# A change to a kernel

A Trainium2 kernel in raw Bass. Each change is traced through the code before it is run; then its result is given, and at the end why.

## The inputs

From the reference program:

~~~python
kernel_name = 'mk_adaln_attn_ffn_d1_seqx_r8_4dcc5e'
~~~

The reference program's inputs, by name, type and shape:

~~~text
x: float32 [2, 512, 128]
cond_1024: float32 [2, 128]
L0_cond_Wx: float32 [128, 512]
L0_cond_Wh: float32 [128, 512]
L0_cond_b: float32 [512]
L0_attn_W_qkv: float32 [128, 384]
L0_attn_b_qkv: float32 [384]
L0_attn_ln_w: float32 [128]
L0_attn_ln_b: float32 [128]
L0_cond2_W_z: float32 [128, 128]
L0_cond2_U_z: float32 [128, 128]
L0_cond2_C_z: float32 [128, 128]
L0_cond2_b_z: float32 [128]
L0_cond2_W_r: float32 [128, 128]
L0_cond2_U_r: float32 [128, 128]
L0_cond2_C_r: float32 [128, 128]
L0_cond2_b_r: float32 [128]
L0_cond2_W: float32 [128, 128]
L0_cond2_U: float32 [128, 128]
L0_cond2_C: float32 [128, 128]
L0_cond2_b: float32 [128]
L0_ffn_gate: float32 [128, 8]
L0_ffn_W1: float32 [8, 128, 256]
L0_ffn_b1: float32 [8, 256]
L0_ffn_W2: float32 [8, 256, 128]
L0_ffn_b2: float32 [8, 128]
~~~

## The kernel

This version passes the check below. Parts that the changes do not touch are left out, as marked.

~~~python
from contextlib import ExitStack
import concourse.bass as bass
from concourse import mybir
F32 = mybir.dt.float32
BF16 = mybir.dt.bfloat16
FP16 = mybir.dt.float16
ALU = mybir.AluOpType
ACT = mybir.ActivationFunctionType
AX = mybir.AxisListType
D = 128
# ... lines 11 to 16 stand in the diff
PROD_SECOND = [(1, 1), (0, 1)]
PROD_X = [(2, 0), (1, 1), (0, 2), (1, 0), (0, 1), (0, 0)]
def adaln_kernel(nc: bass.Bass, t_in, out: bass.AP):
    B, T, _ = t_in["x"].shape
    C = SPAN
    NCH = T // C
    SEG = 2 * C
    NSEG = T // SEG
    LAG = 12
    FIRST = C + LAG
# ... lines 27 to 34 stand in the diff
    NSTATE = QKV + 3 * D
    LX = NSTATE
# ... lines 37 to 39 left out
    with ExitStack() as ctx:
        def sb(name, shape, dt=F32):
            return ctx.enter_context(nc.sbuf_tensor(name, shape, dt))
        def pb(name, shape=(128, 512)):
            return ctx.enter_context(nc.psum_tensor(name, list(shape), F32))
        def sem(name):
            return ctx.enter_context(nc.semaphore(name))
# ... lines 47 to 55 left out
        ident = sb("ident", [128, 128])
# ... lines 57 to 76 left out
        gru_hf = sb("gru_hf", [128, SEG + 1, 3 * B])
# ... lines 78 to 92 left out
        centred = sb("centred", [R, D])
        xln = sb("xln", [R, D])
# ... lines 95 to 118 stand in the diff
        p_a = pb("p_a")
        p_b = pb("p_b")
        lstm_pre = [p[:, 0:C * 4 * B].rearrange("p (t g b) -> p t g b", g=4, b=B) for p in p_lstm]
        r_pre = [p[:, 0:R].rearrange("p (t b) -> p t b", b=B) for p in p_r]
# ... lines 123 to 131 stand in the diff
        small_in = sem("small_in")
        SMALL = 8
# ... lines 134 to 140 stand in the diff
        ident_ready = sem("ident_ready")
        batch_rows_ready = sem("batch_rows_ready")
# ... lines 143 to 154 left out
        def seg_sem(name):
            seg_sems.append(sem(name))
            return seg_sems[-1]
# ... lines 158 to 167 left out
        gru_hf_ready = seg_sem("gru_hf_ready")
# ... lines 169 to 195 left out
        x2_split = seg_sem("x2_split")
        x2p_ready = seg_sem("x2p_ready")
# ... lines 198 to 219 stand in the diff
        def seg_end(eng, n):
            eng.drain().then_inc(seg_done, 1)
            eng.wait_ge(seg_go, n + 1)
            eng.sem_inc(seg_entered, 1)
        def lstm_place(i):
            return i // C, i % C
        def gru_place(i):
            t = i - C - LAG + SEG
            return t // C % 2, t % C
        def before(i):
            return i if i else SEG
        def attentions(first, last):
# ... lines 232 to 237 stand in the diff
                sp.dma_start(dst, src).then_inc(s, 16)
            load(wall[:, LX:LX + 4 * D], t_in["L0_cond_Wx"], lstm_w_in)
            load(wall[:, LH:LH + 4 * D], t_in["L0_cond_Wh"], lstm_w_in)
            load(wall[:, QKV:QKV + 3 * D], t_in["L0_attn_W_qkv"], rest_w_in)
            for g, n in enumerate(("L0_cond2_U_r", "L0_cond2_U_z", "L0_cond2_U")):
                load(wall[:, GH + g * D:GH + (g + 1) * D], t_in[n], rest_w_in)
            for g, n in enumerate(("L0_cond2_W_r", "L0_cond2_W_z", "L0_cond2_W")):
                load(wall[:, GX + g * D:GX + (g + 1) * D], t_in[n], rest_w_in)
            load(gate_w[:, :], t_in["L0_ffn_gate"], ffn_in)
            load(w1[:, :, :], t_in["L0_ffn_W1"].rearrange("e d h -> d e h"), ffn_in)
            load(w2[:, :, :, :], t_in["L0_ffn_W2"].rearrange("e (k p) d -> p e k d", p=128), ffn_in)
            sp.dma_start(b1[:, :, :], t_in["L0_ffn_b1"].rearrange("e (k p) -> p e k", p=128),
                         allow_slow_non_contiguous=True).then_inc(ffn_in, 16)
            load(b2[:, :], t_in["L0_ffn_b2"], ffn_in)
            def end_segment(n):
                sp.wait_ge(seg_done, 4 * (n + 1))
                sp.sem_inc(seg_clearing, 1)
                sp.sem_clear(range(seg_sems[0].num, seg_sems[-1].num + 1))
                sp.drain().then_inc(seg_go, 1)
# ... lines 257 to 278 stand in the diff
            pool.memset(batch_rows[:, :, :], 0.0).then_inc(pool_step, 1)
            pool.memset(onehot[:, :, :], 0.0).then_inc(pool_step, 1)
            pool.wait_ge(pool_step, 3)
            pool.affine_select(out=ident[:, :], in_=ident[:, :], compare_op=ALU.not_equal, fill=1.0, base=0,
                               pattern=[[-1, 128]], channel_multiplier=1).then_inc(ident_ready, 1)
            pool.affine_select(out=batch_rows[:, :, :], in_=batch_rows[:, :, :], compare_op=ALU.not_equal, fill=1.0,
                               base=0, pattern=[[0, 2 * C], [-1, B]], channel_multiplier=1).then_inc(batch_rows_ready, 1)
            for q in range(3):
                pool.affine_select(out=onehot[:, :, :], in_=onehot[:, :, :], compare_op=ALU.not_equal, fill=1.0,
                                   base=-32 * q, pattern=[[0, C], [-1, B]], channel_multiplier=1).then_inc(pool_step, 1)
# ... lines 289 to 292 left out
            for p in range(PARTS_H):
                pool.memset(lstm_h[p][:, SEG, :], 0.0)
# ... lines 295 to 300 stand in the diff
            pool.memset(g_add[:, :], 0.0).then_inc(pool_step, 1)
            pool.wait_ge(pool_step, 7)
            pool.memset(g_add[:, 0:3 * B:3], HSCALE).then_inc(consts_ready, 1)
# ... lines 304 to 309 left out
            def segment(n, first, last):
                atts = attentions(first, last)
                def residual(k):
                    if k:
                        pool.wait_ge(x2_ready, k)
                    pool.tensor_tensor(xln[:, :], xrows[:, bass.ds(2 * n + atts[k][1], 1), :].rearrange("r n d -> r (n d)"),
                                       lnb[:, :], ALU.add).then_inc(xln_ready, 1)
                    pool.wait_ge(xln_ready, k + 1)
                def next_inputs(k):
                    if k:
                        pool.wait_ge(lstm_in_used, k)
                    pool.tensor_copy(xchunk[:, :, :], xTparts[:, :, bass.ds((2 * n + 1 + k) * R, R)]).then_inc(xchunk_ready, 1)
                def inv_std(k):
# ... lines 323 to 349 stand in the diff
            pool.wait_ge(mask_ready, 2)
            pool.wait_ge(first_pre, 1)
            segment(0, True, False)
# ... lines 353 to 358 stand in the diff
                act.dma_start(xrows[b:R:B, :, :], t_in["x"][b].rearrange("(n t) d -> t n d", t=C)).then_inc(x_in, 16)
            act.dma_start(condT[:, :], t_in["cond_1024"].rearrange("b d -> d b"),
                          allow_slow_non_contiguous=True).then_inc(cond_in, 16)
            for g, n in enumerate(("L0_cond2_C_r", "L0_cond2_C_z", "L0_cond2_C")):
# ... lines 363 to 368 left out
            for g, n in enumerate(("L0_cond2_b_r", "L0_cond2_b_z", "L0_cond2_b")):
# ... lines 370 to 376 left out
            assert n_small == SMALL
            def query(k):
                act.wait_ge(q_pre_ready, k)
                act.activation(qT[:, :], p_a[:, 0:R], ACT.Identity, bias=bqk[:, 0:1]).then_inc(q_ready, 1)
            def move_keys(k):
                act.wait_ge(s_pre_ready, k)
                act.activation(kT[:, 0:R], kT[:, R:2 * R], ACT.Copy).then_inc(keys_moved, 1)
            def move_values(k):
# ... lines 385 to 397 stand in the diff
                        act.wait_ge(gru_r_pre_ready, s)
                        act.activation(g_r[:, :], r_pre[c][:, t, :], ACT.Sigmoid).then_inc(gru_r_ready, 1)
                        act.wait_ge(gru_z_pre_ready, s)
                        act.activation(g_zc[:, :], zc_pre[c][:, t, 0, :], ACT.Sigmoid, scale=-1.0).then_inc(gru_zc_ready, 1)
                        act.activation(g_mul[:, 1:3 * B:3], zc_pre[c][:, t, 0, :], ACT.Sigmoid).then_inc(gru_z_ready, 1)
                    if not last:
# ... lines 404 to 406 left out
                        act.activation(l_gates[:, 0:6 * B:2], p_lstm[c][:, j:j + 3 * B], ACT.Sigmoid).then_inc(lstm_sig_ready, 1)
                        act.activation(l_g[:, 1:2 * B:2], p_lstm[c][:, j + 3 * B:j + 4 * B], ACT.Tanh).then_inc(lstm_g_ready, 1)
                    if i in steps:
                        c, t = gru_place(i)
                        act.wait_ge(gru_c_pre_ready, s)
                        act.activation(g_mul[:, 2:3 * B:3], zc_pre[c][:, t, 1, :], ACT.Tanh).then_inc(gru_t_ready, 1)
# ... lines 413 to 438 stand in the diff
                n[0] += 1
                ins.then_inc(dve_step, 1)
                dve.wait_ge(dve_step, n[0])
            def split3(parts, src, rest, scale=None):
                if scale is None:
                    link(dve.tensor_copy(parts[0], src))
                    link(dve.tensor_tensor(rest, src, parts[0], ALU.subtract))
                else:
                    link(dve.tensor_scalar(parts[0], src, scale, None, ALU.mult))
                    link(dve.scalar_tensor_tensor(out=rest, in0=src, scalar=scale, in1=parts[0],
                                                  op0=ALU.mult, op1=ALU.subtract))
                link(dve.tensor_copy(parts[1], rest))
                return dve.tensor_tensor(parts[2], rest, parts[1], ALU.subtract)
# ... lines 452 to 458 stand in the diff
                dve.wait_ge(xT_pre, (h + 1) * (HALF // R))
                ins = split3([xTparts[:, p, h * HALF:(h + 1) * HALF] for p in range(3)], xT_bank[h][:, :],
                             xrest[:, h * HALF:(h + 1) * HALF])
                link(ins)
            link(dve.tensor_copy(xchunk[:, :, :], xTparts[:, :, 0:R]))
            dve.sem_inc(xT_ready, 1)
            split_w(LH, LH + 4 * D, 1.0 / HSCALE).then_inc(lstm_w_ready, 1)
            dve.wait_ge(small_in, 16 * SMALL)
            dve.wait_ge(vz_pre, 1)
            link(dve.tensor_copy(bias_sum[:, 0:4 * D], bias_in[:, 0:4 * D]))
            link(dve.tensor_tensor(bias_sum[:, 4 * D:7 * D], p_vz[0:B, 0:3 * D], bias_in[:, 4 * D:7 * D], ALU.add))
            link(dve.tensor_copy(bias_p[:, :], bias_sum[:, :]))
            link(dve.tensor_copy(bias_rows[0:B, :], bias_p[:, :]))
            link(dve.tensor_tensor(bias_rest[:, :], bias_sum[:, :], bias_p[:, :], ALU.subtract))
            link(dve.tensor_copy(bias_p[:, :], bias_rest[:, :]))
            link(dve.tensor_copy(bias_rows[32:32 + B, :], bias_p[:, :]))
            dve.tensor_tensor(bias_rows[64:64 + B, :], bias_rest[:, :], bias_p[:, :], ALU.subtract).then_inc(bias_ready, 1)
            dve.wait_ge(same_pre, 1)
            dve.tensor_scalar(mask[:, :], p_same[:, 0:R], SCORE_SCALE, None, ALU.mult).then_inc(mask_same, 1)
            dve.wait_ge(rest_w_in, 16 * 7)
            link(split_w(GH, NSTATE, 1.0 / HSCALE))
# ... lines 480 to 484 left out
            def gru_gates(i, s):
                h = h_of(gru_hf, before(i))
                dve.wait_ge(gru_r_ready, s)
                dve.tensor_tensor(g_rh[0][:, :], g_r[:, :], h, ALU.mult).then_inc(gru_rh1_ready, 1)
                dve.tensor_tensor(g_rhf[:, :], g_r[:, :], h, ALU.mult).then_inc(gru_rhf_ready, 1)
                dve.wait_ge(gru_zc_ready, s)
                dve.tensor_tensor(g_add[:, 2:3 * B:3], g_zc[:, :], h, ALU.mult)
# ... lines 492 to 499 stand in the diff
                dve.tensor_tensor_scan(gru_hf[:, i + 1, :], g_mul[:, :], g_add[:, :], 0.0,
                                       ALU.mult, ALU.add).then_inc(gru_hf_ready, 1)
                dve.wait_ge(gru_hf_ready, s)
                dve.tensor_tensor(gru_h2[:, i + 1, :], h_of(gru_hf, i + 1), h_of(gru_h1, i + 1),
                                  ALU.subtract).then_inc(gru_h2_ready, 1)
            def lstm_cell(i):
                dve.wait_ge(lstm_sig_ready, i + 1)
                dve.tensor_tensor(l_gates[:, 1:2 * B:2], l_gates[:, 2 * B:4 * B:2], l_c[:, 1:2 * B:2],
                                  ALU.mult).then_inc(lstm_fc_ready, 1)
                dve.wait_ge(lstm_fc_ready, i + 1)
                dve.wait_ge(lstm_g_ready, i + 1)
                dve.tensor_tensor_scan(l_c[:, :], l_g[:, :], l_gates[:, 0:2 * B], 0.0,
                                       ALU.mult, ALU.add).then_inc(lstm_c_ready, 1)
            def lstm_state(i):
                o = l_gates[:, 4 * B:6 * B:2]
                dve.wait_ge(lstm_tc_ready, i + 1)
                dve.scalar_tensor_tensor(out=lstm_h[0][:, i + 1, :], in0=o, scalar=HSCALE, in1=l_tc[:, :],
                                         op0=ALU.mult, op1=ALU.mult).then_inc(lstm_h1_ready, 1)
                dve.scalar_tensor_tensor(out=lstm_hf[:, i % 2, :], in0=o, scalar=HSCALE, in1=l_tc[:, :],
                                         op0=ALU.mult, op1=ALU.mult).then_inc(lstm_hf_ready, 1)
                dve.wait_ge(lstm_hf_ready, i + 1)
                dve.tensor_tensor(lstm_h[1][:, i + 1, :], lstm_hf[:, i % 2, :], lstm_h[0][:, i + 1, :],
                                  ALU.subtract).then_inc(lstm_h2_ready, 1)
            def keys(k, saved):
# ... lines 524 to 526 left out
                dve.tensor_scalar(kT[:, R:2 * R], p_b[:, 0:R], bqk[:, 1:2], None, ALU.add).then_inc(k_ready, 1)
            def values(k, saved):
# ... lines 529 to 531 left out
                dve.tensor_tensor(vrows[R:2 * R, :], p_a[R:2 * R, 0:D], bv[R:2 * R, :], ALU.add).then_inc(v_ready, 1)
            def masked_scores(k, saved):
                dve.wait_ge(s_pre_ready, k)
                dve.tensor_tensor(sT[:, :], p_b[:, 0:R], mask[:, :], ALU.mult).then_inc(s_ready, 1)
            def ln_stats(k, saved):
                dve.wait_ge(o_ready, k)
                dve.bn_stats(stats[:, :], p_b[0:R, 0:D]).then_inc(ln_step, 1)
# ... lines 539 to 541 left out
            def ln_centre(k, saved):
                dve.wait_ge(ln_step, 3 * k - 1)
                dve.tensor_scalar(var_eps[:, :], aggr[:, 1:2], LN_EPS, None, ALU.add).then_inc(var_ready, 1)
                dve.scalar_tensor_tensor(out=centred[:, :], in0=p_b[0:R, 0:D], scalar=aggr[:, 0:1], in1=lnw[:, :],
                                         op0=ALU.subtract, op1=ALU.mult).then_inc(ln_step, 1)
            def residual(k, saved):
                dve.wait_ge(ln_step, 3 * k)
                dve.wait_ge(rstd_ready, k)
                dve.wait_ge(xln_ready, k)
                if saved is not None:
                    dve.wait_ge(x2_saved, saved)
                dve.scalar_tensor_tensor(out=x2rows[:, :], in0=centred[:, :], scalar=rstd[:, 0:1], in1=xln[:, :],
                                         op0=ALU.mult, op1=ALU.add).then_inc(x2_ready, 1)
            def split_a(k, saved):
                dve.wait_ge(x2T_ready, k)
                dve.tensor_copy(x2parts[0][:, :], p_a[:, 0:R]).then_inc(x2p_ready, 1)
            def split_b(k, saved):
                dve.wait_ge(x2p_ready, 3 * k - 2)
                dve.tensor_tensor(x2rest[:, :], p_a[:, 0:R], x2parts[0][:, :], ALU.subtract).then_inc(x2_split, 1)
# ... lines 561 to 563 left out
            def split_d(k, saved):
                dve.wait_ge(x2p_ready, 3 * k - 1)
# ... lines 566 to 579 stand in the diff
                        lstm_cell(i)
                    if i in steps:
# ... lines 582 to 636 stand in the diff
                return pe.matmul(out_, lhsT, rhs, start=start, stop=True, skip_group_check=True)
            def by_step(x):
                return x.rearrange("p (t b) -> p t b", b=B)
            def lstm_from_x(c, g):
                mm(lstm_pre[c][:, :, g, :], bias_rows[:, g * D:(g + 1) * D], onehot[:, :, :], start=(g == 0))
                for a, b in PROD_X:
                    ins = mm(lstm_pre[c][:, :, g, :], w(a, LX + g * D), by_step(xchunk[:, b, :]))
                return ins
# ... lines 645 to 648 left out
            for n in range(NCH):
                h, j = n * R // HALF, n * R % HALF
                pe.transpose(xT_bank[h][:, j:j + R], xrows[:, n, :], ident[0:R, 0:R]).then_inc(xT_pre, 1)
            pe.wait_ge(cond_in, 16 * 4)
            mm(p_vz[0:B, 0:3 * D], condT[:, :], cw[:, :], start=True).then_inc(vz_pre, 1)
            pe.wait_ge(batch_rows_ready, 1)
            batches = batch_rows[:, :, :].rearrange("p t b -> p (t b)")
            mm(p_same[:, 0:R], batches, batches[:, 0:R], start=True).then_inc(same_pre, 1)
# ... lines 657 to 662 left out
            for g in range(4):
                ins = mm(lstm_pre[0][:, 0, g, :], wall[:, LH + g * D:LH + (g + 1) * D], condT[:, :])
            ins.then_inc(first_pre, 1)
            pe.wait_ge(rest_w_ready, 1)
            def lstm_products(i, pairs):
                c, t = lstm_place(i)
                for g in range(4):
                    for a, b in pairs:
                        ins = mm(lstm_pre[c][:, t, g, :], w(a, LH + g * D), lstm_h[b][:, before(i), :])
                return ins
            def gru_products(i, g, pairs):
                c, t = gru_place(i)
                h = [gru_h1[:, before(i), 2:3 * B:3], gru_h2[:, before(i), :]] if g < 2 else [x[:, :] for x in g_rh]
                for a, b in pairs:
                    ins = mm(gru_outs(c)[g][:, t, :], w(a, GH + g * D), h[b])
                return ins
            pairs = PROD_FIRST + PROD_SECOND
            def states(c):
# ... lines 681 to 686 stand in the diff
                    ins.then_inc(done, 1)
            def values(k, c):
                pe.wait_ge(q_ready, k)
                for m, (a, b) in enumerate(pairs):
                    ins = mm(p_a[R:2 * R, 0:D], states(c)[b], w(a, QKV + 2 * D), start=(m == 0))
                ins.then_inc(v_pre_ready, 1)
            def scores(k, c):
                pe.wait_ge(k_ready, k)
                mm(p_b[:, 0:R], kT[:, :], qT[:, :], start=True).then_inc(s_pre_ready, 1)
            def output(k, c):
                pe.wait_ge(s_ready, k)
                pe.wait_ge(v_ready, k)
                mm(p_b[0:R, 0:D], sT[:, :], vrows[:, :], start=True).then_inc(o_ready, 1)
            def columns(k, c):
                pe.wait_ge(x2_ready, k)
                pe.transpose(p_a[:, 0:R], x2rows[:, :], ident[0:R, 0:R]).then_inc(x2T_ready, 1)
            def gru_from_x(part):
                def piece(k, c):
                    outs = gru_outs(c % 2)
                    if part == 0:
                        for g in range(3):
                            mm(outs[g], bias_rows[:, (4 + g) * D:(5 + g) * D], onehot[:, :, :], start=(g < 2))
                    pe.wait_ge(x2p_ready, 3 * (k - 1) + part + 1)
                    for g in range(3):
                        for a in range(3 - part):
                            mm(outs[g], w(a, GX + g * D), by_step(x2parts[part][:, :]))
# ... lines 713 to 722 stand in the diff
                        if s:
# ... lines 724 to 730 left out
                    if not last:
# ... lines 732 to 737 left out
                    if i in steps:
# ... lines 739 to 742 left out
                        gru_products(i, 2, PROD_SECOND).then_inc(gru_c_pre_ready, 1)
# ... lines 744 to 797 stand in the diff
        "L0_cond2_C", "L0_cond2_b", "L0_ffn_gate", "L0_ffn_W1", "L0_ffn_b1", "L0_ffn_W2", "L0_ffn_b2"]
def kernel(**inputs):
# ... lines 800 to 805 left out
    for name in _INS:
        a = _np.ascontiguousarray(inputs[name])
        arrays[f"in_{name}"] = a
        t_in[name] = nc.dram_tensor(f"in_{name}", a.shape, _mybir.dt.from_np(a.dtype), kind="ExternalInput").ap()
    out = nc.dram_tensor("out_0", inputs["x"].shape, _mybir.dt.float32, kind="ExternalOutput").ap()
# ... lines 811 to 813 left out
~~~

## The check

Each version is built for the chip and then run in the instruction-level simulator with its race detector on. The run must end, and the outputs must be finite and agree with the reference within bounds. A version can fail by a data race, a semaphore race, a deadlock, NaN or inf, wrong values, a read of memory that it has not written, or a refusal by the build. The simulator fills memory that was never written with NaN and refuses most reads of bytes that still belong to an earlier tile.

## Change 1, to the kernel above

~~~diff
--- before.py
+++ after.py
@@ -11,6 +11,7 @@
 SPAN = 32
 LN_EPS = 1e-5
 NE, HID = 8, 256
+EULER = 2.718281828459045
 HSCALE = 4096.0
 PARTS_W, PARTS_H = 3, 2
 PROD_FIRST = [(2, 0), (1, 0), (0, 0)]
@@ -27,8 +28,10 @@
     R = C * B
     TOK = T * B
     NT = TOK // 128
+    TILE = 128 // B
     KH = HID // 128
     HALF = 512
+    assert TILE == SEG and KH == 2
     LH = 0
     GH = LH + 4 * D
     QKV = GH + 3 * D
@@ -95,24 +98,30 @@
         x2rows = sb("x2rows", [R, D])
         x2parts = [sb(f"x2parts{p}", [128, R], BF16) for p in range(3)]
         x2rest = sb("x2rest", [128, R])
-        hist = sb("hist", [128, LAG * B + TOK])
-        hT = hist[:, LAG * B:]
+        gathered = sb("gathered", [128, TILE, B])
+        tile_h = sb("tile_h", [128, 128])
         gate_w = sb("gate_w", [128, NE])
         w1 = sb("w1", [128, NE, HID])
         w2 = sb("w2", [128, NE, KH, D])
         b1 = sb("b1", [128, NE, KH])
         b2 = sb("b2", [NE, D])
-        logits = sb("logits", [128, NT, NE])
-        top = sb("top", [128, NT, 8])
-        raw_gate = sb("raw_gate", [128, NT, NE])
-        struck = sb("struck", [128, NT, NE])
-        gates = sb("gates", [128, NT, NE])
-        row_a = sb("row_a", [128, NT])
-        row_b = sb("row_b", [128, NT])
-        gates_T = sb("gates_T", [NE, TOK])
-        hidden = sb("hidden", [128, 2, KH, TOK])
-        acc = sb("acc", [128, NT, D])
-        x2_dram = nc.dram_tensor("x2_scratch", [TOK, D], F32, kind="Internal").ap()
+        logits = sb("logits", [128, NE])
+        largest = sb("largest", [128, 8])
+        expo = sb("expo", [128, NE])
+        euler = sb("euler", [128, NE])
+        exps = sb("exps", [128, NE])
+        probs = sb("probs", [128, NE])
+        top = sb("top", [128, 8])
+        struck = sb("struck", [128, NE])
+        chosen = sb("chosen", [128, NE])
+        row_sum = sb("row_sum", [128, 1])
+        row_inv = sb("row_inv", [128, 1])
+        gates = sb("gates", [128, NE])
+        gates_T = sb("gates_T", [NE, 128])
+        hidden = sb("hidden", [128, KH, 128])
+        tail_hidden = sb("tail_hidden", [128, NE, KH, 128])
+        acc = sb("acc", [128, D])
+        x2all = sb("x2all", [128, NT + 1, D])
         p_lstm = [pb(f"p_lstm{c}") for c in range(2)]
         p_r = [pb(f"p_r{c}") for c in range(2)]
         p_zc = [pb(f"p_zc{c}") for c in range(2)]
@@ -123,9 +132,10 @@
         zc_pre = [p[:, 0:2 * R].rearrange("p (t g b) -> p t g b", g=2, b=B) for p in p_zc]
         xT_bank = [p_a, p_b]
         p_vz, p_same = p_r[1], p_zc[1]
-        hid_bank = p_lstm + p_r
-        eo_bank = p_zc
-        gT_bank = [p_a, p_b]
+        def expert_banks(last):
+            return (p_lstm[0], p_lstm[1]) if last else (p_a, p_b)
+        tail_banks = p_lstm + p_r
+        tail_out_banks = p_zc
         lstm_w_in = sem("lstm_w_in")
         rest_w_in = sem("rest_w_in")
         cond_in = sem("cond_in")
@@ -134,7 +144,6 @@
         x_in = sem("x_in")
         ffn_in = sem("ffn_in")
         x2_saved = sem("x2_saved")
-        x2_back = sem("x2_back")
         stored = sem("stored")
         pool_step = sem("pool_step")
         dve_step = sem("dve_step")
@@ -198,22 +207,32 @@
         keys_moved = seg_sem("keys_moved")
         values_moved = seg_sem("values_moved")
         lstm_in_used = seg_sem("lstm_in_used")
-        hist_saved = seg_sem("hist_saved")
+        tile_moved = seg_sem("tile_moved")
+        gathering = seg_sem("gathering")
+        logits_ready = seg_sem("logits_ready")
+        gate_step = seg_sem("gate_step")
+        exps_ready = seg_sem("exps_ready")
+        gT_pre = seg_sem("gT_pre")
+        gT_ready = seg_sem("gT_ready")
+        hid_pre = seg_sem("hid_pre")
+        hid_ready = seg_sem("hid_ready")
+        eo_pre = seg_sem("eo_pre")
+        acc_in = seg_sem("acc_in")
+        acc_ready = seg_sem("acc_ready")
+        acc_saved = seg_sem("acc_saved")
         seg_done = sem("seg_done")
         seg_clearing = sem("seg_clearing")
         seg_entered = sem("seg_entered")
         seg_go = sem("seg_go")
-        logits_pre = sem("logits_pre")
-        f_dve = sem("f_dve")
-        exp_ready = sem("exp_ready")
-        gates_ready = sem("gates_ready")
-        gT_pre = sem("gT_pre")
-        gT_ready = sem("gT_ready")
-        acc0_pre = sem("acc0_pre")
-        hid_pre = sem("hid_pre")
-        hid_ready = sem("hid_ready")
-        eo_pre = sem("eo_pre")
-        acc_ready = sem("acc_ready")
+        tail_logits_ready = sem("tail_logits_ready")
+        tail_gate_step = sem("tail_gate_step")
+        tail_exps_ready = sem("tail_exps_ready")
+        tail_gT_pre = sem("tail_gT_pre")
+        tail_gT_ready = sem("tail_gT_ready")
+        tail_hid_pre = sem("tail_hid_pre")
+        tail_hid_ready = sem("tail_hid_ready")
+        tail_eo_pre = sem("tail_eo_pre")
+        tail_acc_ready = sem("tail_acc_ready")
         block = ctx.enter_context(nc.Block())
         def w(part, col):
             return wparts[:, part, col:col + D]
@@ -232,6 +251,19 @@
             return [(C, 0)] if first else [(0, -1)] if last else [(0, -1), (C, 0)]
         def gru_steps(first, last):
             return range(FIRST, SEG) if first else range(C + LAG) if last else range(SEG)
+        def expert_work(first, last):
+            if first:
+                return {}
+            work = [("gates", 0, 0), ("bias", 0, 0)]
+            for e in range(NE):
+                work += [("hidden", e, j) for j in range(KH)] + [("out", e, j) for j in range(KH)]
+            if last:
+                steps = range(1, C + LAG)
+            else:
+                steps = list(range(LAG, C)) + [C + LAG] + list(range(C + LAG + 2, SEG))
+            return dict(zip(steps, work))
+        LOGITS = C + LAG + 1
+        GATE_STEPS = {i: j for j, i in enumerate([LOGITS + 1, LOGITS + 2, LOGITS + 3] + list(range(LOGITS + 5, LOGITS + 16)))}
         @block.sync
         def _(sp):
             def load(dst, src, s):
@@ -257,22 +289,32 @@
             def save_x2(n, first, last):
                 for k, (_, c) in enumerate(attentions(first, last)):
                     sp.wait_ge(x2_ready, k + 1)
-                    sp.dma_start(x2_dram[bass.ds((2 * n + c) * R, R), :], x2rows[:, :]).then_inc(x2_saved, 16)
+                    half = c % 2 * R
+                    sp.dma_start(x2all[half:half + R, bass.ds(n + 1 + c, 1), :].rearrange("r n d -> r (n d)"),
+                                 x2rows[:, :]).then_inc(x2_saved, 16)
+            def slot(n):
+                return x2all[:, bass.ds(n - 1, 1), :].rearrange("r n d -> r (n d)")
             save_x2(0, True, False)
             end_segment(0)
             with sp.Fori(1, NSEG) as n:
+                sp.wait_ge(x2_saved, 16 * (2 * n - 1))
+                sp.dma_start(acc[:, :], slot(n)).then_inc(acc_in, 16)
                 save_x2(n, False, False)
+                sp.wait_ge(acc_ready, NE + 1)
+                sp.dma_start(slot(n), acc[:, :]).then_inc(acc_saved, 16)
+                sp.wait_ge(acc_saved, 16)
                 end_segment(n)
             save_x2(NSEG, False, True)
-            sp.wait_ge(x2_saved, 16 * NCH)
-            sp.dma_start(acc[:, :, :], x2_dram.rearrange("(k p) d -> p k d", p=128)).then_inc(x2_back, 16)
-            end_segment(NSEG)
-            steps = 128 // B
-            for k in range(NT):
-                sp.wait_ge(acc_ready, NE * NT + k + 1)
+            def store(lo, hi):
                 for b in range(B):
-                    sp.dma_start(out[b, k * steps:(k + 1) * steps, :], acc[b:128:B, k, :]).then_inc(stored, 16)
-            sp.wait_ge(stored, 16 * NT * B)
+                    sp.dma_start(out[b, lo * TILE:hi * TILE, :].rearrange("(k t) d -> t k d", t=TILE),
+                                 x2all[b:128:B, lo + 1:hi + 1, :]).then_inc(stored, 16)
+            store(0, NT - 2)
+            sp.wait_ge(acc_ready, NE + 1)
+            store(NT - 2, NT - 1)
+            sp.wait_ge(tail_acc_ready, NE + 1)
+            store(NT - 1, NT)
+            sp.wait_ge(stored, 16 * 3 * B)
         @block.gpsimd
         def _(pool):
             pool.memset(ident[:, :], 0.0).then_inc(pool_step, 1)
@@ -295,6 +337,10 @@
             for h in (gru_h1, gru_hf, gru_h2):
                 pool.memset(h[:, 0:FIRST + 1, :], 0.0)
             pool.memset(xTparts[:, :, TOK:], 0.0)
+            pool.memset(gathered[:, :, :], 0.0)
+            pool.memset(x2all[:, 0, :], 0.0)
+            pool.memset(gates[:, :], 0.0)
+            pool.memset(euler[:, :], EULER)
             pool.memset(l_c[:, :], 0.0)
             pool.memset(l_g[:, :], 0.0)
             pool.memset(g_mul[:, :], 0.0)
@@ -323,27 +369,31 @@
                     pool.wait_ge(var_ready, k + 1)
                     pool.tensor_tensor(rstd[:, :], var_eps[:, :], neghalf[:, :], ALU.pow).then_inc(rstd_ready, 1)
                     pool.wait_ge(rstd_ready, k + 1)
-                def keep_states(lo, hi, token):
-                    pool.tensor_copy(hist[:, bass.ds((token + LAG) * B, (hi - lo) * B)].rearrange("p (t b) -> p t b", b=B),
-                                     gru_hf[:, lo + 1:hi + 1, 2:3 * B:3]).then_inc(hist_saved, 1)
+                def gather(lo, hi, step):
+                    pool.tensor_copy(gathered[:, step:step + hi - lo, :], gru_hf[:, lo + 1:hi + 1, 2:3 * B:3]).then_inc(gathering, 1)
                 if not first:
-                    keep_states(C, SEG, (n - 1) * SEG - LAG)
+                    pool.tensor_copy(tile_h[:, :], gathered[:, :, :].rearrange("p t b -> p (t b)")).then_inc(tile_moved, 1)
+                    pool.wait_ge(tile_moved, 1)
+                    gather(FIRST, SEG, 0)
                 if not last:
                     next_inputs(0)
                 residual(0)
                 inv_std(0)
                 if not last:
-                    if not first:
-                        pool.wait_ge(gru_hf_ready, C)
-                        keep_states(0, C, n * SEG - LAG - C)
+                    next_inputs(1)
+                if not first:
+                    pool.wait_ge(gru_hf_ready, C)
+                    gather(0, C, SEG - FIRST)
+                    if not last:
                         residual(1)
-                    next_inputs(1)
-                    if not first:
                         inv_std(1)
-                else:
                     pool.wait_ge(gru_hf_ready, C + LAG)
-                    keep_states(0, C + LAG, n * SEG - LAG - C)
-                seg_end(pool, n)
+                    gather(C, C + LAG, SEG - LAG)
+                if not first and not last:
+                    pool.wait_ge(gate_step, 3)
+                    pool.tensor_tensor(exps[:, :], euler[:, :], expo[:, :], ALU.pow).then_inc(exps_ready, 1)
+                if not last:
+                    seg_end(pool, n)
             pool.wait_ge(x_in, 16 * B)
             pool.wait_ge(small_in, 16 * SMALL)
             pool.wait_ge(xT_ready, 1)
@@ -353,6 +403,8 @@
             with pool.Fori(1, NSEG) as n:
                 segment(n, False, False)
             segment(NSEG, False, True)
+            pool.wait_ge(tail_gate_step, 3)
+            pool.tensor_tensor(exps[:, :], euler[:, :], expo[:, :], ALU.pow).then_inc(tail_exps_ready, 1)
         @block.scalar
         def _(act):
             for b in range(B):
@@ -385,13 +437,21 @@
                 act.wait_ge(o_ready, k)
                 act.activation(vrows[0:R, :], vrows[R:2 * R, :], ACT.Copy).then_inc(values_moved, 1)
             side = {1: query, 4: move_keys, 5: move_values}
+            def relu(e, j, last):
+                act.wait_ge(hid_pre, KH * e + j + 1)
+                act.activation(hidden[:, j, :], expert_banks(last)[0][:, 0:128], ACT.Relu, bias=b1[:, e, j:j + 1],
+                               scale=1.0 / HSCALE).then_inc(hid_ready, 1)
             def segment(n, first, last):
                 steps = gru_steps(first, last)
                 starts = [a for a, _ in attentions(first, last)]
+                work = expert_work(first, last)
                 for i in range(C + LAG if last else SEG):
                     for k, a in enumerate(starts):
                         if i - a in side:
                             side[i - a](k + 1)
+                    what, e, j = work.get(i - 1, ("", 0, 0))
+                    if what == "hidden":
+                        relu(e, j, last)
                     if i in steps:
                         s = i - steps[0] + 1
                         c, t = gru_place(i)
@@ -413,26 +473,19 @@
                     if not last:
                         act.wait_ge(lstm_c_ready, i + 1)
                         act.activation(l_tc[:, :], l_c[:, 1:2 * B:2], ACT.Tanh).then_inc(lstm_tc_ready, 1)
-                seg_end(act, n)
+                if not last:
+                    seg_end(act, n)
             act.wait_ge(consts_ready, 1)
             act.wait_ge(small_in, 16 * SMALL)
             segment(0, True, False)
+            act.wait_ge(ffn_in, 16 * 5)
             with act.Fori(1, NSEG) as n:
                 segment(n, False, False)
             segment(NSEG, False, True)
-            act.wait_ge(ffn_in, 16 * 5)
-            act.wait_ge(f_dve, 3)
-            act.activation(logits[:, :, :], logits[:, :, :], ACT.Exp, scale=1.0 / HSCALE).then_inc(exp_ready, 1)
-            i = 0
-            for e in range(NE):
-                for k in range(KH):
-                    for h in range(TOK // HALF):
-                        act.wait_ge(hid_pre, i + 1)
-                        if e >= 2:
-                            act.wait_ge(eo_pre, (e - 1) * NT)
-                        act.activation(hidden[:, e % 2, k, h * HALF:(h + 1) * HALF], hid_bank[i % 4][:, :], ACT.Relu,
-                                       bias=b1[:, e, k:k + 1], scale=1.0 / HSCALE).then_inc(hid_ready, 1)
-                        i += 1
+            for i in range(KH * NE):
+                act.wait_ge(tail_hid_pre, i + 1)
+                act.activation(tail_hidden[:, i // KH, i % KH, :], tail_banks[i % 4][:, 0:128], ACT.Relu,
+                               bias=b1[:, i // KH, i % KH:i % KH + 1], scale=1.0 / HSCALE).then_inc(tail_hid_ready, 1)
         @block.vector
         def _(dve):
             def link(ins, n=[0]):
@@ -452,7 +505,7 @@
             def split_w(lo, hi, scale=None):
                 return split3([wparts[:, p, lo:hi] for p in range(3)], wall[:, lo:hi], wrest[:, lo:hi], scale)
             link(dve.memset(bias_rows[:, :], 0.0))
-            link(dve.memset(top[:, :, :], -1.0))
+            link(dve.memset(top[:, :], -1.0))
             dve.wait_ge(lstm_w_in, 32)
             split_w(LX, LX + 4 * D).then_inc(lstm_w_ready, 1)
             for h in range(TOK // HALF):
@@ -492,8 +545,8 @@
                 dve.wait_ge(gru_rhf_ready, s)
                 dve.tensor_tensor(g_rh[1][:, :], g_rhf[:, :], g_rh[0][:, :], ALU.subtract).then_inc(gru_rh2_ready, 1)
             def gru_state(i, s, kept):
-                if kept and i == C:
-                    dve.wait_ge(hist_saved, 1)
+                if kept and i == FIRST:
+                    dve.wait_ge(gathering, 1)
                 dve.wait_ge(gru_t_ready, s)
                 dve.tensor_tensor_scan(gru_h1[:, i + 1, :], g_mul[:, :], g_add[:, :], 0.0,
                                        ALU.mult, ALU.add).then_inc(gru_h1_ready, 1)
@@ -566,14 +619,65 @@
                 dve.tensor_tensor(x2parts[2][:, :], x2rest[:, :], x2parts[1][:, :], ALU.subtract).then_inc(x2p_ready, 1)
             side = {1: [keys], 2: [values], 3: [masked_scores], 4: [ln_stats], 5: [ln_variance], 6: [ln_centre],
                     7: [residual], 8: [split_a], 9: [split_b, split_c], 10: [split_d]}
+            def gate_operations(bank):
+                return [
+                    lambda: dve.tensor_copy(logits[:, :], bank[:, 0:NE]),
+                    lambda: dve.max(largest[:, :], logits[:, :]),
+                    lambda: dve.tensor_scalar(expo[:, :], logits[:, :], largest[:, 0:1], 1.0 / HSCALE,
+                                              ALU.subtract, ALU.mult),
+                    lambda: dve.tensor_reduce(row_sum[:, :], exps[:, :], AX.X, ALU.add),
+                    lambda: dve.reciprocal(row_inv[:, :], row_sum[:, :]),
+                    lambda: dve.tensor_scalar(probs[:, :], exps[:, :], row_inv[:, 0:1], None, ALU.mult),
+                    lambda: dve.max(largest[:, :], probs[:, :]),
+                    lambda: dve.tensor_copy(top[:, 0:2], largest[:, 0:2]),
+                    lambda: dve.match_replace(struck[:, :], top[:, :], probs[:, :], -2.0),
+                    lambda: dve.scalar_tensor_tensor(out=chosen[:, :], in0=struck[:, :], scalar=0.0, in1=probs[:, :],
+                                                     op0=ALU.is_lt, op1=ALU.mult),
+                    lambda: dve.tensor_reduce(row_sum[:, :], chosen[:, :], AX.X, ALU.add),
+                    lambda: dve.tensor_scalar(row_sum[:, :], row_sum[:, :], 1e-12, None, ALU.max),
+                    lambda: dve.reciprocal(row_inv[:, :], row_sum[:, :]),
+                    lambda: dve.tensor_scalar(gates[:, :], chosen[:, :], row_inv[:, 0:1], None, ALU.mult),
+                ]
+            gate_ops = gate_operations(p_a)
+            def next_gates(j):
+                if j == 0:
+                    dve.wait_ge(logits_ready, 1)
+                elif j == 3:
+                    dve.wait_ge(exps_ready, 1)
+                else:
+                    dve.wait_ge(gate_step, j)
+                gate_ops[j]().then_inc(gate_step, 1)
+            def expert_sums(what, e, j, last):
+                bank_h, bank_e = expert_banks(last)
+                total = x2all[:, NT - 1, :] if last else acc[:, :]
+                if what == "gates":
+                    dve.wait_ge(gT_pre, 1)
+                    dve.tensor_copy(gates_T[:, :], bank_h[0:NE, 0:128]).then_inc(gT_ready, 1)
+                elif what == "bias":
+                    dve.wait_ge(eo_pre, 1)
+                    if last:
+                        dve.wait_ge(x2_saved, 16 * (NCH - 1))
+                    else:
+                        dve.wait_ge(acc_in, 16)
+                    dve.tensor_tensor(total, bank_e[:, 0:D], total, ALU.add).then_inc(acc_ready, 1)
+                elif what == "out" and j == KH - 1:
+                    dve.wait_ge(eo_pre, e + 2)
+                    dve.wait_ge(acc_ready, e + 1)
+                    dve.scalar_tensor_tensor(out=total, in0=bank_e[:, 0:D], scalar=gates[:, e:e + 1], in1=total,
+                                             op0=ALU.mult, op1=ALU.add).then_inc(acc_ready, 1)
             def segment(n, first, last):
                 steps = gru_steps(first, last)
                 atts = attentions(first, last)
                 kept = not first
+                work = expert_work(first, last)
                 for i in range(C + LAG if last else SEG):
                     for k, (a, c) in enumerate(atts):
                         for piece in side.get(i - a, []):
                             piece(k + 1, None if first else 16 * (2 * n + c))
+                    if i - 1 in work:
+                        expert_sums(*work[i - 1], last)
+                    if not first and not last and i in GATE_STEPS:
+                        next_gates(GATE_STEPS[i])
                     if i in steps:
                         gru_gates(i, i - steps[0] + 1)
                     if not last:
@@ -582,55 +686,30 @@
                         gru_state(i, i - steps[0] + 1, kept)
                     if not last:
                         lstm_state(i)
-                seg_end(dve, n)
+                if not last:
+                    seg_end(dve, n)
             segment(0, True, False)
             with dve.Fori(1, NSEG) as n:
                 segment(n, False, False)
             segment(NSEG, False, True)
-            lg = p_a[:, 0:NT * NE].rearrange("p (k e) -> p k e", e=NE)
-            def over_experts(x):
-                return x[:, :].unsqueeze(2).broadcast_to([128, NT, NE])
-            def fstep(ins, n=[0]):
-                n[0] += 1
-                ins.then_inc(f_dve, 1)
-                dve.wait_ge(f_dve, n[0])
-            dve.wait_ge(logits_pre, 1)
-            fstep(dve.tensor_copy(raw_gate[:, :, :], lg))
-            fstep(dve.tensor_reduce(row_a[:, :], raw_gate[:, :, :], AX.X, ALU.max))
-            fstep(dve.tensor_tensor(logits[:, :, :], raw_gate[:, :, :], over_experts(row_a), ALU.subtract))
-            dve.wait_ge(exp_ready, 1)
-            fstep(dve.tensor_reduce(row_a[:, :], logits[:, :, :], AX.X, ALU.add))
-            fstep(dve.reciprocal(row_b[:, :], row_a[:, :]))
-            fstep(dve.tensor_tensor(raw_gate[:, :, :], logits[:, :, :], over_experts(row_b), ALU.mult))
-            for k in range(NT):
-                ins = dve.max(logits[:, k, :], raw_gate[:, k, :])
-            fstep(ins)
-            fstep(dve.tensor_copy(top[:, :, 0:2], logits[:, :, 0:2]))
-            for k in range(NT):
-                ins = dve.match_replace(struck[:, k, :], top[:, k, :], raw_gate[:, k, :], -2.0)
-            fstep(ins)
-            fstep(dve.scalar_tensor_tensor(out=gates[:, :, :], in0=struck[:, :, :], scalar=0.0, in1=raw_gate[:, :, :],
-                                           op0=ALU.is_lt, op1=ALU.mult))
-            fstep(dve.tensor_reduce(row_a[:, :], gates[:, :, :], AX.X, ALU.add))
-            fstep(dve.tensor_scalar(row_a[:, :], row_a[:, :], 1e-12, None, ALU.max))
-            fstep(dve.reciprocal(row_b[:, :], row_a[:, :]))
-            dve.tensor_tensor(gates[:, :, :], gates[:, :, :], over_experts(row_b), ALU.mult).then_inc(gates_ready, 1)
-            for h in range(TOK // HALF):
-                dve.wait_ge(gT_pre, h + 1)
-                dve.tensor_copy(gates_T[:, h * HALF:(h + 1) * HALF], gT_bank[h][0:NE, :]).then_inc(gT_ready, 1)
-            dve.wait_ge(x2_back, 16)
-            for k in range(NT):
-                dve.wait_ge(acc0_pre, k // 4 * 4 + 4)
-                dve.tensor_tensor(acc[:, k, :], eo_bank[k // 4][:, k % 4 * D:(k % 4 + 1) * D], acc[:, k, :],
-                                  ALU.add).then_inc(acc_ready, 1)
-            dve.wait_ge(gates_ready, 1)
+            dve.wait_ge(tail_logits_ready, 1)
+            for j, operation in enumerate(gate_operations(tail_out_banks[1])):
+                if j == 3:
+                    dve.wait_ge(tail_exps_ready, 1)
+                elif j:
+                    dve.wait_ge(tail_gate_step, j)
+                operation().then_inc(tail_gate_step, 1)
+            dve.wait_ge(tail_gT_pre, 1)
+            dve.tensor_copy(gates_T[:, :], p_a[0:NE, 0:128]).then_inc(tail_gT_ready, 1)
+            dve.wait_ge(x2_saved, 16 * NCH)
+            dve.wait_ge(tail_eo_pre, 1)
+            last_tile = x2all[:, NT, :]
+            dve.tensor_tensor(last_tile, p_b[:, 0:D], last_tile, ALU.add).then_inc(tail_acc_ready, 1)
             for e in range(NE):
-                for k in range(NT):
-                    dve.wait_ge(eo_pre, e * NT + k // 4 * 4 + 4)
-                    dve.wait_ge(acc_ready, e * NT + k + 1)
-                    dve.scalar_tensor_tensor(out=acc[:, k, :], in0=eo_bank[k // 4][:, k % 4 * D:(k % 4 + 1) * D],
-                                             scalar=gates[:, k, e:e + 1], in1=acc[:, k, :],
-                                             op0=ALU.mult, op1=ALU.add).then_inc(acc_ready, 1)
+                dve.wait_ge(tail_eo_pre, e + 2)
+                dve.wait_ge(tail_acc_ready, e + 1)
+                dve.scalar_tensor_tensor(out=last_tile, in0=tail_out_banks[e % 2][:, 0:D], scalar=gates[:, e:e + 1],
+                                         in1=last_tile, op0=ALU.mult, op1=ALU.add).then_inc(tail_acc_ready, 1)
         @block.tensor
         def _(pe):
             def mm(out_, lhsT, rhs, start=False):
@@ -681,6 +760,10 @@
                 lo = 1 if c == 0 else 1 + C
                 return [lstm_h[p][:, lo:lo + C, :].rearrange("p t b -> p (t b)") for p in range(PARTS_H)]
             def queries_keys(k, c):
+                if k == 2:
+                    pe.wait_ge(hid_ready, sum(1 for i, x in expert_work(False, False).items() if i < C and x[0] == "hidden"))
+                    pe.wait_ge(acc_ready, 1 + sum(1 for i, x in expert_work(False, False).items()
+                                                  if i < C and x[0] == "out" and x[2] == KH - 1))
                 for j, (out_, done) in enumerate(((p_a, q_pre_ready), (p_b, k_pre_ready))):
                     for m, (a, b) in enumerate(pairs):
                         ins = mm(out_[:, 0:R], w(a, QKV + j * D), states(c)[b], start=(m == 0))
@@ -713,10 +796,33 @@
                 return piece
             side = {0: queries_keys, 1: values, 2: scores, 3: output, 7: columns, 8: gru_from_x(0), 9: gru_from_x(1),
                     10: gru_from_x(2)}
-            AHEAD = 16
+            AHEAD = [4, 5, 6, 11]
+            def experts(what, e, j, last, logits_before):
+                bank_h, bank_e = expert_banks(last)
+                if what == "gates":
+                    pe.transpose(bank_h[0:NE, 0:128], gates[:, :], ident[:, :]).then_inc(gT_pre, 1)
+                elif what == "bias":
+                    pe.wait_ge(gT_ready, 1)
+                    mm(bank_e[:, 0:D], gates_T[:, :], b2[:, :], start=True).then_inc(eo_pre, 1)
+                elif what == "hidden":
+                    if e or j:
+                        pe.wait_ge(hid_ready, KH * e + j)
+                    else:
+                        pe.wait_ge(tile_moved, 1)
+                    if logits_before:
+                        pe.wait_ge(gate_step, 1)
+                    mm(bank_h[:, 0:128], w1[:, e, j * 128:(j + 1) * 128], tile_h[:, :], start=True).then_inc(hid_pre, 1)
+                elif what == "out":
+                    if j == 0:
+                        pe.wait_ge(hid_ready, KH * (e + 1))
+                        pe.wait_ge(acc_ready, e + 1)
+                    ins = mm(bank_e[:, 0:D], hidden[:, j, :], w2[:, e, j, :], start=(j == 0))
+                    if j == KH - 1:
+                        ins.then_inc(eo_pre, 1)
             def segment(n, first, last):
                 steps = gru_steps(first, last)
                 atts = attentions(first, last)
+                work = expert_work(first, last)
                 for i in range(C + LAG if last else SEG):
                     s = i - steps[0]
                     if i in steps:
@@ -744,54 +850,46 @@
                     for k, (a, c) in enumerate(atts):
                         if i - a in side:
                             side[i - a](k + 1, c)
-                    if not last and AHEAD <= i % C < AHEAD + 4:
-                        k, g = i // C + 1, i % C - AHEAD
+                    if i in work:
+                        experts(*work[i], last, not last and i > LOGITS)
+                    if not first and not last and i == LOGITS:
+                        pe.wait_ge(gathering, 3)
+                        mm(p_a[:, 0:NE], gathered[:, :, :].rearrange("p t b -> p (t b)"), gate_w[:, :],
+                           start=True).then_inc(logits_ready, 1)
+                    if not last and i % C in AHEAD:
+                        k, g = i // C + 1, AHEAD.index(i % C)
                         pe.wait_ge(xchunk_ready, k)
                         ins = lstm_from_x(k % 2, g)
                         if g == 3:
                             ins.then_inc(lstm_in_used, 1)
-                seg_end(pe, n)
+                if not last:
+                    seg_end(pe, n)
             segment(0, True, False)
+            pe.wait_ge(ffn_in, 16 * 5)
             with pe.Fori(1, NSEG) as n:
                 segment(n, False, False)
             segment(NSEG, False, True)
-            pe.wait_ge(ffn_in, 16 * 5)
-            for k in range(NT):
-                ins = mm(p_a[:, k * NE:(k + 1) * NE], hT[:, k * 128:(k + 1) * 128], gate_w[:, :], start=(k == 0))
-            ins.then_inc(logits_pre, 1)
-            def hidden_rows(e):
-                i = e * KH * (TOK // HALF)
-                for k in range(KH):
-                    for h in range(TOK // HALF):
-                        if i >= 4:
-                            pe.wait_ge(hid_ready, i - 3)
-                        mm(hid_bank[i % 4][:, :], w1[:, e, k * 128:(k + 1) * 128], hT[:, h * HALF:(h + 1) * HALF],
-                           start=True).then_inc(hid_pre, 1)
-                        i += 1
-            def expert_out(e):
-                pe.wait_ge(hid_ready, (e + 1) * KH * (TOK // HALF))
-                for k in range(NT):
-                    if k % 4 == 0:
-                        pe.wait_ge(acc_ready, e * NT + k + 4)
-                    for j in range(KH):
-                        ins = mm(eo_bank[k // 4][:, k % 4 * D:(k % 4 + 1) * D], hidden[:, e % 2, j, k * 128:(k + 1) * 128],
-                                 w2[:, e, j, :], start=(k % 4 == 0 and j == 0))
-                    ins.then_inc(eo_pre, 1)
-            hidden_rows(0)
-            pe.wait_ge(gates_ready, 1)
-            for k in range(NT):
-                h, j = divmod(k * 128, HALF)
-                ins = pe.transpose(gT_bank[h][0:NE, j:j + 128], gates[:, k, :], ident[:, :])
-                if k % 4 == 3:
-                    ins.then_inc(gT_pre, 1)
-            for k in range(NT):
-                pe.wait_ge(gT_ready, k // 4 + 1)
-                mm(eo_bank[k // 4][:, k % 4 * D:(k % 4 + 1) * D], gates_T[:, k * 128:(k + 1) * 128], b2[:, :],
-                   start=(k % 4 == 0)).then_inc(acc0_pre, 1)
+            rows = gathered[:, :, :].rearrange("p t b -> p (t b)")
+            def tail_rows(i):
+                if i >= 4:
+                    pe.wait_ge(tail_hid_ready, i - 3)
+                mm(tail_banks[i % 4][:, 0:128], w1[:, i // KH, i % KH * 128:(i % KH + 1) * 128], rows,
+                   start=True).then_inc(tail_hid_pre, 1)
+            pe.wait_ge(gathering, 3)
+            mm(tail_out_banks[1][:, 0:NE], rows, gate_w[:, :], start=True).then_inc(tail_logits_ready, 1)
+            for i in range(KH * NE):
+                tail_rows(i)
+            pe.wait_ge(tail_gate_step, 14)
+            pe.transpose(p_a[0:NE, 0:128], gates[:, :], ident[:, :]).then_inc(tail_gT_pre, 1)
+            pe.wait_ge(tail_gT_ready, 1)
+            mm(p_b[:, 0:D], gates_T[:, :], b2[:, :], start=True).then_inc(tail_eo_pre, 1)
             for e in range(NE):
-                if e + 1 < NE:
-                    hidden_rows(e + 1)
-                expert_out(e)
+                pe.wait_ge(tail_hid_ready, KH * (e + 1))
+                if e >= 2:
+                    pe.wait_ge(tail_acc_ready, e)
+                for j in range(KH):
+                    ins = mm(tail_out_banks[e % 2][:, 0:D], tail_hidden[:, e, j, :], w2[:, e, j, :], start=(j == 0))
+                ins.then_inc(tail_eo_pre, 1)
 _INS = ["x", "cond_1024", "L0_cond_Wx", "L0_cond_Wh", "L0_cond_b", "L0_attn_W_qkv", "L0_attn_b_qkv",
         "L0_attn_ln_w", "L0_attn_ln_b", "L0_cond2_W_z", "L0_cond2_U_z", "L0_cond2_C_z", "L0_cond2_b_z",
         "L0_cond2_W_r", "L0_cond2_U_r", "L0_cond2_C_r", "L0_cond2_b_r", "L0_cond2_W", "L0_cond2_U",
~~~

### Trace

1. The diff, in order.
- Constants: `EULER`, `TILE`, and the assertion `TILE == SEG and KH == 2`.
- SBUF: `hist`, the batched gate buffers, the large `hidden` and the DRAM scratch go; `gathered`, `tile_h`, per-tile gate buffers, `tail_hidden` and `x2all` come.
- PSUM: experts use `p_a`/`p_b` in the loop and `p_lstm` in the last segment; the tail uses `p_lstm + p_r` and `p_zc`.
- Semaphores: new segment and tail sets; `x2_back` and `hist_saved` go.
- `expert_work`, `LOGITS`, `GATE_STEPS`: the new schedule.
- SP: x2 goes to `x2all`, `acc` in and out, three stores.
- Pool: four memsets, `gather` for `keep_states`, `next_inputs(1)` placed anew, `pow` for the exponential.
- ACT: `relu` in the loop and in the tail.
- DVE: gate operations and `expert_sums`.
- PE: waits in `queries_keys`, `experts`, logits, `AHEAD = [4, 5, 6, 11]`, the tail.

2. Shapes. `TILE == SEG` with `SEG` = 64 gives B = 2 and R = 64. The two `xT_bank` halves of 512 columns fit TOK = 1024, so T = 512, NSEG = 8, NCH = 16, NT = 8. `hist` (about 4 KiB), `acc` (4 KiB), `gates_T` (4 KiB) and `hidden` (16 KiB) shrink or leave. `tail_hidden` takes 8 KiB and `x2all` 4.5 KiB. Space falls.

3. Does the schedule cover all the work? There are 2 + 8·4 = 34 items. Middle steps are 12..31, 44, 46..63, which is 39 places. Expert 4 has hidden at 30 and 31 and out at 44 and 46; expert 7 ends at 58. The last segment has 43 places. `GATE_STEPS` is 46, 47, 48 and 50..60, fourteen for fourteen operations. The counts agree.

4. Tile alignment. In segment n, `gather(FIRST, SEG, 0)` fills positions 0..19, `gather(0, C, 20)` fills 20..51, and `gather(C, C+LAG, 52)` fills 52..63. Segment 1 treats zeros: `gathered`, `gates` and `x2all[:, 0, :]` are memset. `save_x2` puts chunk 2n-1 in slot n, upper half, and chunk 2n in slot n+1, lower half. Segment n then works on slot n-1, the last on slot 7, the tail on slot 8. The stores read slots 1..6, 7 and 8. These match.

5. Do expert and attention work collide in `p_a`/`p_b`? At step 32 `queries_keys` waits `hid_ready` 10 (five experts, two each) and `acc_ready` 5 (bias plus four). Before step 12, `gru_from_x(1)` has waited for `x2parts[1]`, which needs the last read of `p_a`. `experts` waits `gate_step` 1 after the logits before it reuses `p_a`. For `p_b`, out 44 starts the group and out 46 adds, with only `p_a` written between. The Trainium skill's PSUM page says two engines on one bank and quadrant at once collide; these waits separate them.

6. SP counts. Before segment n, 2n-1 saves exist, matching `16 * (2 * n - 1)`. `acc_ready` reaches NE + 1 = 9. `acc_saved` is waited before `end_segment` clears. Stores are 3·2, matching `16 * 3 * B`. This closes.

7. Pool against PE in the middle segments. Pool runs the tile copy, `gather`, `next_inputs(0)`, `residual(0)`, `inv_std(0)`, `next_inputs(1)`. PE step 4 waits `xchunk_ready` 1. `inv_std(0)` needs `var_ready` 1, given by `ln_centre` at DVE step 0+6. PE step 36 waits `xchunk_ready` 2, after `lstm_in_used` 1 at step 11. DVE step 6 does not depend on PE step 36. The middle segments proceed.

8. Can the same Pool order serve segment 0? There `attentions` returns `[(C, 0)]`, so the only attention starts at 32. Pool runs `next_inputs(0)` (`xchunk_ready` = 1), `residual(0)`, then `inv_std(0)` with `pool.wait_ge(var_ready, k + 1)`, value 1. `var_ready` comes only from `ln_centre`, key 6 of DVE's `side`, so at i = 32 + 6 = 38. Only after that does Pool reach `next_inputs(1)`, which brings `xchunk_ready` to 2.

9. PE in segment 0. For i % C in `[4, 5, 6, 11]` with `not last`, i = 36 gives k = 36 // 32 + 1 = 2, hence `pe.wait_ge(xchunk_ready, 2)`. The removed `AHEAD = 16` put this at i = 48, beyond 38; now it precedes 38. PE stops at the end of step 36 until Pool passes `inv_std(0)`.

10. Can DVE reach step 38 with PE stopped at 36? `output` at PE step 35 is already issued, so `ln_stats` at 36 and `ln_variance` at 37 can run. But between them and step 38 stands `lstm_cell(37)`, with `dve.wait_ge(lstm_sig_ready, 38)`. ACT makes that from `p_lstm[1]` at lstm step 37, whose recurrent products read `lstm_h[b][:, before(37), :]`, written by `lstm_state(36)`. PE issues `lstm_products(37, …)` in its iteration 37, which it does not enter. PE's and ACT's own lstm lines are left out, yet those products take the state of step 36 and PE's program is stopped.

11. Could a queue overtake? The PSUM page says the VectorE and ScalarE queues are strict FIFO and that matmuls start and complete in program order; `ln_centre` cannot pass `lstm_cell(37)`. No other line increments `xchunk_ready`: the initial `xchunk` copy by DVE signals `xT_ready` instead. The cycle is PE 36 → `xchunk_ready` 2 → Pool `inv_std(0)` → `var_ready` 1 → DVE 38 → lstm 37 → PE 37. It involves no timing.

12. The tail, briefly: `tail_gate_step` 14, `tail_hid_ready` i-3 for four banks and `tail_acc_ready` e for two output banks are consistent. It lies beyond segment 0.

13. Weighing: the cycle in segment 0 holds on every schedule and comes before any expert work. The forecast is a hang during the first segment, with PE, Pool, DVE and ACT waiting on one another.

Verdict before the run: it deadlocks (chance of passing: 4 in 100).

### Result

The version deadlocked.

~~~text
DeadlockException: Deadlock detected!
simulate(): machine quiescent with 54 timeline(s) still parked — deadlock:
  core 0 I-191: parked on SemWait { wait: SyncWait { sync_type: semaphore, id: 157, ant_name: Some("var_ready"), wait_mode: sem_ge_imm, wait_value: Some(1), wait_reg: None }, receive_overhead_ns: 35 }
  core 0 I-2429: parked on SemWait { wait: SyncWait { sync_type: semaphore, id: 127, ant_name: Some("lstm_sig_ready"), wait_mode: sem_ge_imm, wait_value: Some(38), wait_reg: None }, receive_overhead_ns: 7 }
  core 0 I-489: parked on SemWait { wait: SyncWait { sync_type: semaphore, id: 126, ant_name: Some("lstm_pre_ready"), wait_mode: sem_ge_imm, wait_value: Some(38), wait_reg: None }, receive_overhead_ns: 8 }
[cut]
~~~

## Trying a fix

Steps 8 to 11 found this. The parked `var_ready` wait for 1 is Pool's `inv_std(0)`; `lstm_sig_ready` 38 is `lstm_cell(37)` before DVE's `ln_centre`. Segment 0 needs `next_inputs(1)` before `inv_std(0)`, but middle segments, whose PE step 7 needs `x2_ready`, must keep it afterwards.

~~~diff
--- before.py
+++ after.py
@@ -378,7 +378,9 @@
                 if not last:
                     next_inputs(0)
+                if first:
+                    next_inputs(1)
                 residual(0)
                 inv_std(0)
-                if not last:
+                if not first and not last:
                     next_inputs(1)
                 if not first:
~~~

In segment 0 the second copy now waits only for `lstm_in_used` 1 from PE step 11, so `xchunk_ready` 2 no longer depends on `var_ready`, and `residual(0)` and `inv_std(0)` still precede their use at step 39. Counts and space stay the same. The remaining risk is a fault in the expert schedule or the tail, which no run has yet reached; recounting its banks and waits found none. Chance of passing: 82 in 100.

The patched version passed the check.

The pass confirms that the cycle in segment 0 is gone and that the expert schedule and the tail run on to correct outputs; the patched version was not run on a chip. The patch cures the fault and keeps the whole change. In segment 0 Pool's `residual(0)` now stands behind the second copy and its wait for `lstm_in_used` 1; its result is first used at step 39.

## Why change 1 failed

The rule comes from the code: a queue that runs in order must not hold, in front of an increment, a wait that is met only after another queue has used that increment. `AHEAD = 16` protected the old Pool order, since PE's wait for the second chunk stood at i = 48, past 38. The PSUM page states strict FIFO for ScalarE, VectorE and GpSimdE and program order for matmuls, so a chip would hang too (not run).

The trace in hindsight. Steps 8 to 11 decided it and hold. Recounted: 34 items, 39 middle places, 43 in the last segment, 14 gate steps, `hid_ready` 10 and `acc_ready` 5 before the attention of step 32.

Step 10 rested in part on left-out PE and ACT lines, and said so; the message bears it out with a wait parked for `lstm_pre_ready` 38. PE's own parked wait is not in the printed part of the message and is read from the code. Step 7's order for the middle segments stays in the patched version, which passes, as do the schedule of step 3 and the tail of step 12.

To carry over. When a change moves a consumer's wait earlier in an unrolled schedule, check every form of the segment against it, here also the first, which has only one attention: the producer's queue may hold a wait in one of them that is met only at a later step than the moved one.
